# A change to a kernel

A Trainium2 kernel in raw Bass. Each change is traced through the code before it is run; then its result is given, and at the end why.

## The inputs

The reference program's inputs, by name, type and shape:

~~~text
L0_attn_x: float32 [2, 1024, 128]
L0_attn_Wq: float32 [128, 128]
L0_attn_Wk: float32 [128, 128]
L0_attn_Wv: float32 [128, 128]
L0_attn_Wo: float32 [128, 128]
L0_attn_lambda_q1: float32 [4]
L0_attn_lambda_k1: float32 [4]
L0_attn_lambda_q2: float32 [4]
L0_attn_lambda_k2: float32 [4]
L0_attn_subln_g: float32 [8]
L0_ffn_ln_w: float32 [128]
L0_ffn_Wg: float32 [128, 8]
L0_ffn_bg: float32 [8]
L0_ffn_W1a: float32 [8, 128, 512]
L0_ffn_b1a: float32 [8, 512]
L0_ffn_W1b: float32 [8, 128, 512]
L0_ffn_b1b: float32 [8, 512]
L0_ffn_W2: float32 [8, 512, 128]
L0_ffn_b2: float32 [8, 128]
L1_attn_attention_mask: int32 [4, 256]
L1_attn_ln_attn_g: float32 [128]
L1_attn_ln_attn_b: float32 [128]
L1_attn_Wq: float32 [128, 128]
L1_attn_bq: float32 [128]
L1_attn_Wk: float32 [128, 128]
L1_attn_bk: float32 [128]
L1_attn_Wv: float32 [128, 128]
L1_attn_bv: float32 [128]
L1_attn_ln_conv_g: float32 [128]
L1_attn_ln_conv_b: float32 [128]
L1_attn_conv_w: float32 [128, 32, 4]
L1_attn_conv_b: float32 [128]
L1_attn_ln_boom_g: float32 [128]
L1_attn_ln_boom_b: float32 [128]
L1_attn_Wb: float32 [512, 128]
L1_attn_bb: float32 [512]
L1_attn_Wu: float32 [128, 512]
L1_attn_bu: float32 [128]
L1_ffn_router_w: float32 [128, 16]
L1_ffn_router_b: float32 [16]
L1_ffn_w_gate: float32 [16, 128, 176]
L1_ffn_w_up: float32 [16, 128, 176]
L1_ffn_w_down: float32 [16, 176, 128]
L1_ffn_sw_gate: float32 [128, 176]
L1_ffn_sw_up: float32 [128, 176]
L1_ffn_sw_down: float32 [176, 128]
~~~

## The kernel

This version passes the check below. Parts that the changes do not touch are left out, as marked.

~~~python
import math
from contextlib import ExitStack
import concourse.bass as bass
from concourse import mybir
F32 = mybir.dt.float32
BF16 = mybir.dt.bfloat16
I32 = mybir.dt.int32
U32 = mybir.dt.uint32
ALU = mybir.AluOpType
ACT = mybir.ActivationFunctionType
AX = mybir.AxisListType.X
P = 128
NB, S = 2, 1024
N = NB * S
NT = N // P
QT = S // P
C = 512
NC = N // C
TPC = C // P
NH, HD = 16, 4
VD = 2 * HD + 1
NG = NB * 8
GB = 3
RH = 32
# ... lines 25 to 30 stand in the diff
OUT_POS = 5
CREDIT = 3
STEPS = 16
MAX_PER_STEP = (3, 2, 2, 2, 3, 2, 2, 2, 3, 2, 2, 2, 3, 2, 0, 0)
OUT_STEP = 2
E0, F0 = 8, 512
E1, F1 = 16, 176
# ... lines 38 to 40 left out
CP = -(-CAP // CR)
# ... lines 42 to 46 left out
R_B1A, R_B1B, R_BB, R_BQKV = 0, 4 * E0, 8 * E0, 8 * E0 + 4
R_GB = R_BQKV + 3
R_LNW, R_SUBLN = R_GB + 6, R_GB + 7
R_N = R_SUBLN + 1
# ... lines 51 to 54 left out
def program(nc, ctx, a, out):
    def sb(name, shape, dt=F32):
        return ctx.enter_context(nc.sbuf_tensor(name, shape, dt))
    def sem(name):
        return ctx.enter_context(nc.semaphore(name))
    ident = sb("ident", [P, P])
# ... lines 61 to 66 stand in the diff
    zeros = XS[:].rearrange("p t d -> p (t d)")[:, N - 2 * N // 4:N]
    XT = sb("XT", [P, N])
# ... lines 69 to 76 stand in the diff
    lams = sb("lams", [P, 8])
    gfac = sb("gfac", [P, 1])
    VR = sb("VR", [R_N, P])
    VC = sb("VC", [P, R_N])
    wo = sb("wo", [P, P])
    wg0 = sb("wg0", [P, E0])
    bg0 = sb("bg0", [P, E0])
    b2 = sb("b2", [E0, P])
    rev0 = sb("rev0", [P, E0])
# ... lines 86 to 90 left out
    rw = sb("rw", [P, E1])
    rbb = sb("rbb", [P, E1])
# ... lines 93 to 100 left out
    with ExitStack() as first:
        def sa(name, shape, dt=F32):
            return first.enter_context(nc.sbuf_tensor(name, shape, dt))
        wq2 = sa("wq2", [P, 4, P])
        cosT = sa("cosT", [P, S])
        sinT = sa("sinT", [P, S])
        ra = sa("ra", [P, 2, C])
        rb = sa("rb", [P, 2, C])
        parts = sa("parts", [P, 2, 3, N], BF16)
        ones_rows = sa("ones_rows", [NG * 4, 2, S], BF16)
        KM = [sa(f"KM{u}", [P, 4, S], BF16) for u in range(GB)]
        QG = [sa(f"QG{u}", [P, S], BF16) for u in range(GB)]
        Q2 = [sa(f"Q2{u}", [P, S], BF16) for u in range(GB)]
        VG = [sa(f"VG{u}", [P, QT, 2, VD]) for u in range(GB)]
        V = sa("V", [P, QT, NB * NH, VD])
        E = [sa(f"E{u}", [P, 4, C]) for u in range(3)]
        mx = [sa(f"mx{u}", [P, QT, 4]) for u in range(GB)]
        TM = sa("TM", [P, QT, 4, RH], BF16)
# ... lines 119 to 124 stand in the diff
    Lb = sb("Lb", [P, NT, E1])
    oh = sb("oh", [P, 2, NT, E1])
    top = sb("top", [P, 8, NT])
    WE = sb("WE", [P, NT, E0])
    WET = sb("WET", [E0, N])
# ... lines 130 to 134 left out
    gs = sb("gs", [P, 2, C])
    G = sb("G", [P, 2, 4, C])
    HT = sb("HT", [P, NB, S + 3])
    QF = sb("QF", [P, N])
    KF = sb("KF", [P, N])
    VF = sb("VF", [P, N])
    X0 = sb("X0", [P, NT, P])
    cwm = sb("cwm", [P, 4, P])
    cwt = sb("cwt", [P, 4, P])
    w3t = sb("w3t", [P, 3, P])
    wbt = sb("wbt", [P, 4, P])
# ... lines 146 to 160 left out
    XE = VF[:, 0:EB * CR * RW].rearrange("p (b r w) -> p b r w", b=EB, r=CR)
# ... lines 162 to 164 left out
    HS = sb("HS", [FT, 2, C])
    H = sb("H", [FT, 2, 2, C])
    YE = KF[:, 0:EB * CR * P].rearrange("p (b r d) -> p b r d", b=EB, r=CR)
    YG = G[:].rearrange("p u f c -> p (u f c)").rearrange("p (t k d) -> p t k d", k=2, d=P)
    SM = [ctx.enter_context(nc.psum_tensor(f"SM{i}", [P, 2 * C], F32)) for i in range(2)]
    ST = [ctx.enter_context(nc.psum_tensor(f"ST{i}", [P, C], F32)) for i in range(3)]
    PV = ctx.enter_context(nc.psum_tensor("PVp", [P, C], F32))
    BK = [SM[0][:, 0:C], SM[0][:, C:2 * C], SM[1][:, 0:C], SM[1][:, C:2 * C],
          ST[0][:, :], ST[1][:, :], ST[2][:, :], PV[:, :]]
    qrows = nc.dram_tensor("qrows", [NG, 4, RH, S], BF16, kind="Internal").ap()
    krows = nc.dram_tensor("krows", [NG, 4, RH, S], BF16, kind="Internal").ap()
    xslots = nc.dram_tensor("xslots", [SLOTS, RW], F32, kind="Internal").ap()
    orows = nc.dram_tensor("orows", [2 * N, P], F32, kind="Internal").ap()
    in_x, in_w, in_tab, in_v, in_ffn, in_mix, in_moe = (sem(n) for n in (
        "in_x", "in_w", "in_tab", "in_v", "in_ffn", "in_mix", "in_moe"))
    const_set = sem("const_set")
# ... lines 181 to 192 left out
    s_ready, s_taken = sem("s_ready"), sem("s_taken")
# ... lines 194 to 197 left out
    var_ready, std_ready = sem("var_ready"), sem("std_ready")
    tok_ready = sem("tok_ready")
    tr_ready, tr_taken = sem("tr_ready"), sem("tr_taken")
    mo_ready, mo_taken = sem("mo_ready"), sem("mo_taken")
    fm_ready = sem("fm_ready")
    r0_ready, r0_exp, we_ready = sem("r0_ready"), sem("r0_exp"), sem("we_ready")
# ... lines 204 to 211 left out
    up_ready, gelu_done = sem("up_ready"), sem("gelu_done")
    lg_ready, prob_exp, prob_sub = sem("lg_ready"), sem("prob_exp"), sem("prob_sub")
# ... lines 214 to 221 left out
    qkv_ready, qkv_taken, pool_done = sem("qkv_ready"), sem("qkv_taken"), sem("pool_done")
# ... lines 223 to 225 left out
    result_ready, stored = sem("result_ready"), sem("stored")
# ... lines 227 to 234 left out
    def use(g, pos):
        return 33 + 34 * g + pos
    @block.sync
    def _(sp):
# ... lines 239 to 241 left out
        sp.dma_start(ident[:], a["ident"]).then_inc(in_x, 16)
# ... lines 243 to 248 left out
        sp.dma_start(VR[R_SUBLN:R_SUBLN + 1, :].rearrange("o (h d) -> o h d", h=NH),
                     a["subln_g"].partition_broadcast(NH).unsqueeze(0)).then_inc(in_v, 16)
        for r, n in ((R_B1A, "b1a"), (R_B1B, "b1b")):
            sp.dma_start(VR[r:r + 4 * E0, :], a[n].rearrange("e (f p) -> (e f) p", p=P)).then_inc(in_v, 16)
        sp.dma_start(VR[R_BB:R_BB + 4, :], a["bb"].rearrange("(f p) -> f p", p=P)).then_inc(in_v, 16)
        for r, n in ((R_BQKV, "bq"), (R_BQKV + 1, "bk"), (R_BQKV + 2, "bv"), (R_GB, "ln_conv_g"),
                     (R_GB + 1, "ln_conv_b"), (R_GB + 2, "ln_attn_g"), (R_GB + 3, "ln_attn_b"),
                     (R_GB + 4, "ln_boom_g"), (R_GB + 5, "ln_boom_b"), (R_LNW, "ln_w")):
            sp.dma_start(VR[r:r + 1, :], a[n].unsqueeze(0)).then_inc(in_v, 16)
        sp.wait_ge(const_set, 2)
        for rws, dst in ((2, qrows), (0, krows)):
# ... lines 260 to 262 left out
            else:
                sp.dma_start(dst.rearrange("g a r t -> (g a) r t")[:, 0:2, :], ones_rows[:]).then_inc(pads_stored, 16)
# ... lines 265 to 287 left out
        sp.dma_start(wg0[:], a["Wg"]).then_inc(in_ffn, 16)
        sp.dma_start(bg0[:], a["bg"].partition_broadcast(P)).then_inc(in_ffn, 16)
        sp.dma_start(rev0[:], a["rev0"].partition_broadcast(P)).then_inc(in_ffn, 16)
        sp.dma_start(b2[:], a["b2"]).then_inc(in_ffn, 16)
# ... lines 292 to 298 left out
        sp.dma_start(rw[:], a["router_w"]).then_inc(in_moe, 16)
        sp.dma_start(rowid[:], a["rowid"]).then_inc(in_moe, 16)
        for dst, n in ((rbb[:], "router_b"), (rev1[:], "rev1"), (base1[:], "base1"), (seg[:], "seg")):
            sp.dma_start(dst, a[n].partition_broadcast(P)).then_inc(in_moe, 16)
# ... lines 303 to 306 left out
        sp.dma_start(xslots.rearrange("(e p r) d -> p e (r d)", e=E1, p=P),
                     empty.unsqueeze(1).to_broadcast([P, E1, CR * RW])).then_inc(zeroed, 16)
# ... lines 309 to 312 left out
        sp.wait_ge(pv_step, (NG - GB) * STEPS + CREDIT)
        load_group(0, NG - 1)
        sp.wait_ge(tok_ready, NC)
# ... lines 316 to 354 left out
        for t in range(0, NT, 4):
            sp.wait_ge(result_ready, t // 4 + 1)
            sp.dma_start(ov[:, t:t + 4, :], XS[:, t:t + 4, :]).then_inc(stored, 16)
        sp.wait_ge(stored, 16 * NT // 4)
    @block.gpsimd
    def _(pool):
# ... lines 361 to 364 left out
        pool.memset(V[:, :, :, 2 * HD:VD], 1.0).then_inc(const_set, 1)
        pool.wait_ge(const_set, 2)
# ... lines 367 to 377 left out
        pool.wait_ge(pv_step, (NG - GB) * STEPS + CREDIT)
        pool.tensor_copy(VG[0][:], V[:, :, 2 * (NG - 1):2 * NG, :]).then_inc(vg_ready, 1)
# ... lines 380 to 394 left out
        with pool.Fori(0, E1 // EB) as i:
            for b in range(EB):
                pool.wait_ge(ye_taken, i * EB + (b + 3))
                pool.sem_inc(rows_weighed, 1)
                for r in range(CR):
                    pool.indirect_dma_start(
                        orows[:, :], bass.IndirectOffsetOnAxis(ap=oid[0:CP, b, r:r + 1].bitcast(U32), axis=0),
                        YE[0:CP, b, r, :], None, bounds_check=2 * N - 1, oob_is_err=False).then_inc(y_scattered[b], 16)
    @block.tensor
    def _(pe):
        pe.wait_ge(const_set, 2)
# ... lines 406 to 411 left out
        pe.transpose(BK[7][:, 0:R_N], VR[:], ident[0:R_N, 0:R_N]).then_inc(vec_ready, 1)
# ... lines 413 to 415 left out
        pe.sem_inc(pv_step, CREDIT)
# ... lines 417 to 431 left out
        def max_scores(v, k, pos, g):
            qt, aa = divmod(k, 4)
            slot = (1 + pos) % 2
            pe.wait_ge(s_taken, use(g, pos) + 1)
# ... lines 436 to 439 left out
        def max_rows(g, pos):
            slot = (1 + pos) % 2
            pe.wait_ge(tm_ready, g + 2)
            pe.wait_ge(s_taken, use(g, pos) + 1)
# ... lines 444 to 447 left out
        def turn_outputs(g, pos, phase):
            slot = (1 + pos) % 2
            pe.wait_ge(pv_evac, 2 * g + 1)
            pe.wait_ge(s_taken, use(phase, pos) + 1)
# ... lines 452 to 454 left out
        def group(g, u, round_, last):
# ... lines 456 to 460 left out
            def scores(s, aa):
                half, kt = divmod(s, QT)
                pe.wait_ge(exp_done, g * (4 * STEPS) + (4 * s + aa + 1))
                if s == 0 and aa == 0:
                    pe.wait_ge(s_taken, use(g, 0) + 2)
                pe.matmul(ST[(u + s + aa) % 3][:], KM[u][:, aa, P * kt:P * (kt + 1)],
                          Q2[u][:, C * half:C * (half + 1)], start=True, stop=True).then_inc(st_ready, 1)
            def outputs(s):
                half, kt = divmod(s, QT)
# ... lines 470 to 474 left out
                for aa in range(4):
                    ins = pe.matmul(PV[RH * aa:RH * aa + VD, :], VG[u][:, kt, aa // 2, :],
                                    E[(u + s) % 3][:, aa, :], start=(kt == 0), stop=(kt == QT - 1))
# ... lines 478 to 500 left out
        for k in range(4 * QT):
            max_scores(0, k, k - 33 + 34, -1)
        max_rows(-1, 4 * QT + 1)
        with pe.Fori(0, (NG - 1) // GB) as i:
            for u in range(GB):
# ... lines 506 to 530 stand in the diff
                ins = pe.transpose(BK[c][0:E0, P * k:P * (k + 1)], WE[:, TPC * c + k, :], ident[:])
            ins.then_inc(wet_ready, 1)
        for c in range(NC):
            pe.wait_ge(wet_taken, c + 1)
            for k in range(TPC):
                t = TPC * c + k
                ins = pe.matmul(BK[4 + c][:, P * k:P * (k + 1)], WET[:, P * t:P * (t + 1)], b2[:], start=True, stop=True)
            ins.then_inc(mo_ready, 1)
        pe.wait_ge(mo_taken, 2 * NC)
        pe.sem_inc(y_ready, 2)
        with pe.Fori(0, E0 // 2) as i:
            def up0(u, c, f):
                j = 16 * u + 4 * c + f
                pe.wait_ge(g_done, i * 32 + (j + 1))
                for y, w in ((0, w1a), (1, w1b)):
                    ins = pe.matmul(BK[2 * (j % 2) + y], w[:, u, P * f:P * (f + 1)], XT[:, C * c:C * (c + 1)],
                                    start=True, stop=True)
                ins.then_inc(ab_ready, 1)
            def down0(n):
# ... lines 550 to 552 left out
                for k in range(TPC):
# ... lines 554 to 566 left out
        pe.wait_ge(cwm_ready, 1)
        for bank, src, n in ((4, cwm, 4), (5, w3, 3), (6, wb, 4), (7, wu, 4)):
            if bank < 6:
                pe.wait_ge(acc_done, 32 + 5)
# ... lines 571 to 580 stand in the diff
                    lo = P * (t % QT) + tap
# ... lines 582 to 621 stand in the diff
                ins = pe.matmul(BK[2 * (j_parity(j)) + y][0:FT, 0:n], w(y), x, start=True, stop=True)
            ins.then_inc(gu_ready, 1)
        def shared_down(c):
            pe.wait_ge(h_done, 2 * c + 4)
            pe.wait_ge(shared_taken, c + 1)
            for k in range(TPC):
# ... lines 628 to 637 left out
        for c in range(NC):
            for f in range(2):
                up1(2 * c + f, XT[:, C * c:C * (c + 1)], C, lambda y, f=f: swg[:, y, FT * f:FT * (f + 1)])
# ... lines 641 to 643 left out
        def turn1(b, loads, e):
            pe.wait_ge(slots_loaded[b], loads)
            pe.wait_ge(xe_taken, e + 1)
            for r in range(CR):
                ins = pe.transpose(BK[6 + b % 2][:, CP * r:CP * (r + 1)], XE[0:CP, b, r, 0:P], ident[0:CP, 0:CP])
# ... lines 649 to 682 left out
    def _(act):
        chain = Chain(act, act_step)
        for c in range(NC):
            act.wait_ge(xT_ready, c + 1)
            act.copy(XT[:, C * c:C * (c + 1)], BK[c]).then_inc(xT_copied, 1)
        act.wait_ge(vec_ready, 1)
        act.copy(VC[:], BK[7][:, 0:R_N]).then_inc(vec_copied, 1)
        act.wait_ge(const_set, 2)
        act.wait_ge(lam_sum, 1)
        act.activation(lams[:, 2:4], lams[:, 0:2], ACT.Exp).then_inc(lam_exp, 1)
        for c in range(NC):
            act.wait_ge(v_ready, c + 1)
            b, kt = c // 2, TPC * (c % 2)
            act.copy(V[:, kt:kt + TPC, NH * b:NH * (b + 1), 0:2 * HD],
                     BK[2 * c].rearrange("p (k h d) -> p k h d", k=TPC, h=NH)).then_inc(v_copied, 1)
        act.wait_ge(zeroed, 16)
        act.sem_inc(exp_done, CREDIT)
        def evacuate(g, half):
            act.wait_ge(pv_step, g * STEPS + (QT * (half + 1) + CREDIT))
            act.copy(PVs[:, C * half:C * (half + 1)], PV[:]).then_inc(pv_evac, 1)
        def group(g, u, last):
            for s in range(STEPS):
# ... lines 705 to 711 left out
                if s == QT:
                    act.wait_ge(s_ready, g * 34 + (33 + OUT_POS + 1) if not last else use(NG - 1, 0) + 1)
                    evacuate(g, 0)
        with act.Fori(0, (NG - 1) // GB) as i:
            for u in range(GB):
# ... lines 717 to 750 stand in the diff
            act.wait_ge(wet_ready, c + 1)
            act.copy(WET[:, C * c:C * (c + 1)], BK[c][0:E0, :]).then_inc(wet_taken, 1)
        with act.Fori(0, E0 // 2) as i:
            for u in range(2):
                act.wait_ge(wec_ready, 2 * i + (u + 1))
                for c in range(NC):
                    for f in range(4):
                        j = 16 * u + 4 * c + f
                        act.wait_ge(ab_ready, i * 32 + (j + 1))
                        act.activation(gs[:, j % 2, :], BK[2 * (j % 2)], ACT.Silu,
                                       bias=B1c[:, u, f:f + 1]).then_inc(silu_done, 1)
        act.wait_ge(tw_ready, 4)
# ... lines 763 to 780 stand in the diff
            for f in range(4):
# ... lines 782 to 789 stand in the diff
        act.activation(Lb[:], La[:], ACT.Exp).then_inc(prob_exp, 1)
        for k in range(2):
            ins = act.copy(XI[:, :, k, 0:P], X[:])
        ins.then_inc(xi_ready, 1)
# ... lines 794 to 800 left out
        def weigh1(b, uses, e):
            act.wait_ge(ye_ready, e + 1)
            act.wait_ge(y_scattered[b], uses * (16 * CR) + 16)
            for r in range(CR):
                ins = act.activation(YE[0:CP, b, r, :], BK[4 + b % 2][0:CP, P * r:P * (r + 1)], ACT.Copy,
                                     scale=slotw[0:CP, b, r:r + 1])
# ... lines 807 to 809 left out
            for u in range(EB):
                silu1(i * EB + (u + 1))
                weigh1(u, i, i * EB + u)
        for e in range(E1 - EB + 1, E1):
# ... lines 814 to 820 stand in the diff
        dve.memset(KM[0][:], 0.0)
        dve.memset(PVs[:], 0.0)
        chain(dve.memset(XS[:], 0.0))
# ... lines 824 to 830 stand in the diff
        for w in range(2):
            src = wqkv[:, w, :].rearrange("p (g a d) -> p g a d", g=8, a=4)
            dst = wq2[:, 2 * w, :].rearrange("p (a g d) -> p g a d", a=4, g=8)
            swp = wq2[:, 2 * w + 1, :].rearrange("p (a g d) -> p g a d", a=4, g=8)
            scale = HD ** -0.5 if w == 0 else 1.0
            dve.tensor_scalar(dst, src, scale, None, ALU.mult)
            s5 = src.rearrange("p g a (h t) -> p g a h t", t=2)
            d5 = swp.rearrange("p g a (h t) -> p g a h t", t=2)
            for t in range(2):
                for aa in range(4):
                    ins = dve.tensor_scalar(d5[:, :, aa, :, t], s5[:, :, aa, :, 1 - t], scale, None, ALU.mult)
# ... lines 842 to 844 left out
        for j in range(2):
            dve.tensor_tensor(lamp[:, j, :], lamv[:, 2 * j, :], lamv[:, 2 * j + 1, :], ALU.mult)
        chain(dve.tensor_scalar(gfac[:], VC[:, R_SUBLN:R_SUBLN + 1], 1.0 - LAMBDA_INIT, None, ALU.mult))
        dve.reduce_sum(lams[:, 0:2], lamp[:], AX).then_inc(lam_sum, 1)
        dve.tensor_scalar(wo[:], wqkv[:, 3, :], gfac[:], None, ALU.mult)
        dve.wait_ge(in_tab, 32)
        for j in range(2 * NC):
            c, w = divmod(j, 2)
            tab = slice(C * (c % 2), C * (c % 2 + 1))
            r, q = ra[:, j % 2, :], rb[:, j % 2, :]
            out_ = [parts[:, w, p, C * c:C * (c + 1)] for p in range(3)]
            dve.wait_ge(qk_ready, j + 1)
            dve.tensor_tensor(r, BK[2 * (j % 4)], cosT[:, tab], ALU.mult)
            ins = dve.tensor_tensor(q, BK[2 * (j % 4) + 1], sinT[:, tab], ALU.mult)
            ins.then_inc(qk_taken, 1)
            dve.wait_ge(qk_taken, j + 1)
            chain(dve.tensor_tensor(r, r, q, ALU.add))
            chain(dve.tensor_copy(out_[0], r))
            chain(dve.tensor_tensor(r, r, out_[0], ALU.subtract))
            chain(dve.tensor_copy(out_[1], r))
            dve.tensor_tensor(out_[2], r, out_[1], ALU.subtract).then_inc(parts_ready, 1)
        dve.wait_ge(lam_exp, 1)
        dve.scalar_tensor_tensor(lams[:, 4:5], lams[:, 3:4], -LAMBDA_INIT, lams[:, 2:3], ALU.add, ALU.subtract)
        dve.wait_ge(const_set, 2)
        dve.wait_ge(v_copied, NC)
        dve.sem_inc(s_taken, 2)
        def take_max(v, k, pos, g):
            qt, aa = divmod(k, 4)
            dve.wait_ge(s_ready, use(g, pos) + 1)
            dve.reduce_max(mx[v][:, qt, aa:aa + 1], SM[(1 + pos) % 2][:], AX).then_inc(s_taken, 1)
        def take_rows(g, v, pos):
            dve.wait_ge(s_taken, use(g, pos) + 2)
            dve.tensor_scalar(TM[:, :, :, 0], mx[v][:], -1.0, None, ALU.mult).then_inc(m_hi, 1)
            dve.wait_ge(m_hi, g + 2)
            dve.scalar_tensor_tensor(TM[:, :, :, 1], mx[v][:], -1.0, TM[:, :, :, 0],
                                     ALU.mult, ALU.subtract).then_inc(tm_ready, 1)
            dve.wait_ge(s_ready, use(g, pos) + 1)
            dve.tensor_tensor(Q2[v][:], SM[(1 + pos) % 2][:], QG[v][:], ALU.add).then_inc(s_taken, 1)
        def take_outputs(g, pos, phase):
            dve.wait_ge(s_ready, use(phase, pos) + 1)
            dve.tensor_copy(OT[:, :, bass.ds(g, 1), :, :].rearrange("p q g a v -> p q (g a) v"),
                            SM[(1 + pos) % 2][:].rearrange("p (q a r) -> p q a r", q=QT, a=4)[:, :, :, 0:VD])\
                .then_inc(s_taken, 1)
# ... lines 888 to 898 left out
        for k in range(4 * QT):
            take_max(0, k, k + 1, -1)
        take_rows(-1, 0, 4 * QT + 1)
        with dve.Fori(0, (NG - 1) // GB) as i:
            for u in range(GB):
# ... lines 904 to 965 stand in the diff
            return v_.unsqueeze(2).to_broadcast([P, NT, e])
        def top2(L, rev, sa_, sb_, e):
            src = L
            for k in range(2):
                chain(dve.tensor_reduce(top[:, 2 * k, :], src, AX, ALU.max))
                chain(dve.tensor_tensor(sa_, src, each(top[:, 2 * k, :], e), ALU.is_equal))
                chain(dve.tensor_tensor(sa_, sa_, row(rev), ALU.mult))
                chain(dve.tensor_reduce(top[:, 2 * k + 1, :], sa_, AX, ALU.max))
                chain(dve.tensor_tensor(oh[:, k, :, 0:e], sa_, each(top[:, 2 * k + 1, :], e), ALU.is_equal))
# ... lines 975 to 991 stand in the diff
        dve.wait_ge(r0_exp, 1)
        chain(dve.tensor_scalar(top[:, 6, :], top[:, 5, :], 1.0, None, ALU.add))
        chain(dve.reciprocal(top[:, 7, :], top[:, 6, :]))
        chain(dve.tensor_tensor(top[:, 6, :], top[:, 7, :], top[:, 5, :], ALU.mult))
# ... lines 996 to 1002 stand in the diff
            def gate0(u, c, f):
                j = 16 * u + 4 * c + f
                dve.wait_ge(silu_done, i * 32 + (j + 1))
                if f == 0:
                    dve.wait_ge(y_ready, i * 8 + (4 * u + c + 1))
                dve.scalar_tensor_tensor(G[:, c % 2, f, :], BK[2 * (j % 2) + 1], VC[:, bass.ds(8 * i + (R_B1B + 4 * u + f), 1)],
                                         gs[:, j % 2, :], ALU.add, ALU.mult).then_inc(g_done, 1)
            def sum0(n):
                u, c = divmod(n, 4)
# ... lines 1012 to 1014 left out
                for k in range(TPC):
                    t = TPC * c + k
                    ins = dve.scalar_tensor_tensor(X[:, t, :], BK[4 + n % 2][:, P * k:P * (k + 1)],
                                                   WEc[:, u, t:t + 1], X[:, t, :], ALU.mult, ALU.add)
# ... lines 1019 to 1027 left out
        dve.memset(HT[:, :, 0:3], 0.0)
        dve.memset(onesS[:], 1.0)
        dve.memset(onesb[:], 1.0)
        chain(dve.memset(cwm[:], 0.0))
        dve.wait_ge(in_mix, 16 * 9)
        for q in range(4):
# ... lines 1034 to 1047 stand in the diff
            chain(dve.tensor_tensor_scan(TMP[:, r], onesS[:], QF[:, r], 0.0, ALU.mult, ALU.add))
            chain(dve.tensor_tensor(TMP[:, r], TMP[:, r], invp[:], ALU.mult))
            chain(dve.tensor_tensor(TMP[:, r], TMP[:, r], KF[:, r], ALU.mult))
# ... lines 1051 to 1067 stand in the diff
        chain(dve.reduce_sum(top[:, 1, :], Lb[:], AX))
        chain(dve.reciprocal(top[:, 2, :], top[:, 1, :]))
        chain(dve.tensor_tensor(La[:], Lb[:], each(top[:, 2, :], E1), ALU.mult))
        top2(La[:], rev1[:], prod[:], Lb[:], E1)
        chain(dve.tensor_tensor(self_[:].rearrange("p e t -> p t e"), oh[:, 0], oh[:, 1], ALU.add))
        chain(dve.tensor_tensor_scan(cumf[:].rearrange("p e t -> p (e t)"), seg[:],
                                     self_[:].rearrange("p e t -> p (e t)"), 0.0, ALU.mult, ALU.add))
        dve.tensor_copy(selb[:], self_[:])
        dve.tensor_copy(ltrib[:], ltri[:])
        dve.tensor_tensor(cumb[:], cumf[:], self_[:], ALU.subtract).then_inc(sel_ready, 1)
        chain(dve.tensor_tensor(top[:, 4, :], top[:, 0, :], top[:, 2, :], ALU.add))
        chain(dve.tensor_scalar(top[:, 4, :], top[:, 4, :], 1e-9, None, ALU.add))
        chain(dve.reciprocal(top[:, 5, :], top[:, 4, :]))
        dve.tensor_tensor(XI[:, :, 0, P], top[:, 0, :], top[:, 5, :], ALU.mult)
        dve.tensor_tensor(XI[:, :, 1, P], top[:, 2, :], top[:, 5, :], ALU.mult)
        dve.tensor_copy(XI[:, :, :, P + 1], rowid[:])
        dve.sem_inc(h_done, 2)
# ... lines 1085 to 1087 left out
        chain(dve.tensor_tensor(posx[:, 0], pos, row(base1[:]), ALU.add))
        chain(dve.scalar_tensor_tensor(posx[:, 0], posx[:, 1], float(FAR), posx[:, 0], ALU.mult, ALU.add))
        for k in range(2):
            chain(dve.tensor_tensor(prod[:], posx[:, 0], oh[:, k], ALU.mult))
            chain(dve.reduce_sum(fidx[:, k, :], prod[:], AX))
        dve.tensor_copy(idx[:].rearrange("p t k -> p k t"), fidx[:]).then_inc(idx_ready, 1)
        def gate_shared(c, f):
# ... lines 1095 to 1098 left out
            dve.tensor_tensor(H[:, c % 2, f, :], HS[:, f, :], BK[2 * f + 1][0:FT, :], ALU.mult).then_inc(h_done, 1)
        def shared_out(c):
            dve.wait_ge(shared_ready, c + 1)
            dve.tensor_tensor(XS[:, TPC * c:TPC * (c + 1), :], BK[4 + c % 2].rearrange("p (k d) -> p k d", d=P),
                              XS[:, TPC * c:TPC * (c + 1), :], ALU.add).then_inc(shared_taken, 1)
        dve.sem_inc(shared_taken, 2)
        chain(dve.tensor_scalar(XS[:], X[:], 2.0, None, ALU.mult))
# ... lines 1106 to 1114 left out
        def gate1(b, uses, e):
# ... lines 1116 to 1118 left out
            for f in range(2):
# ... lines 1120 to 1122 left out
                dve.tensor_tensor(H[:, b % 2, f, 0:CAPN], HS[:, f, 0:CAPN], BK[2 * f + 1][0:FT, 0:CAPN],
                                  ALU.mult).then_inc(h_done, 1)
# ... lines 1125 to 1128 left out
            for u in range(EB):
                b, e = (u + 1) % EB, i * EB + (u + 1)
                take_tokens1((b + 1) % EB, e + 1)
                gate1(b, i if u + 1 < EB else i + 1, e)
        for e in range(E1 - EB + 1, E1):
# ... lines 1134 to 1146 stand in the diff
    "subln_g": "L0_attn_subln_g", "ln_w": "L0_ffn_ln_w", "Wg": "L0_ffn_Wg", "bg": "L0_ffn_bg",
    "W1a": "L0_ffn_W1a", "b1a": "L0_ffn_b1a", "W1b": "L0_ffn_W1b", "b1b": "L0_ffn_b1b", "W2": "L0_ffn_W2",
    "b2": "L0_ffn_b2", "ln_attn_g": "L1_attn_ln_attn_g", "ln_attn_b": "L1_attn_ln_attn_b", "mWq": "L1_attn_Wq",
    "bq": "L1_attn_bq", "mWk": "L1_attn_Wk", "bk": "L1_attn_bk", "mWv": "L1_attn_Wv", "bv": "L1_attn_bv",
    "ln_conv_g": "L1_attn_ln_conv_g", "ln_conv_b": "L1_attn_ln_conv_b", "conv_w": "L1_attn_conv_w",
# ... lines 1152 to 1157 left out
def _constants(np):
    f = np.float32
    d = np.arange(P) % HD
    freq = f(1.0) / f(0.0001) ** (f(2.0) * np.arange(HD // 2, dtype=f) / f(HD))
    angle = np.arange(S, dtype=f)[None, :] * freq[d // 2][:, None]
    sign = np.where(d % 2 == 0, f(-1.0), f(1.0))[:, None]
    return {
        "ident": np.eye(P, dtype=f),
        "cos": np.cos(angle.astype(np.float64)).astype(f),
        "sin": np.sin(angle.astype(np.float64)).astype(f) * sign,
        "rev0": np.arange(E0, 0, -1).astype(f),
# ... lines 1169 to 1191 left out
~~~

## The check

Each version is built for the chip and then run in the instruction-level simulator with its race detector on. The run must end, and the outputs must be finite and agree with the reference within bounds. A version can fail by a data race, a semaphore race, a deadlock, NaN or inf, wrong values, a read of memory that it has not written, or a refusal by the build. The simulator fills memory that was never written with NaN and refuses most reads of bytes that still belong to an earlier tile. The race detector takes semaphore waits and drains, with what follows from them, as order. Queue order serves between TensorE's matmuls and transposes, except in the row-tile case below; on another engine it does not order a compute instruction's write after an earlier compute instruction's read, whatever the distance. It also counts as data races, when nothing orders them, two engines on one PSUM bank and 32-partition quadrant, reads included; two matmuls from different row tiles of one tiling mode into one bank and quadrant; and two Pool instructions in which different Q7 cores both read or both write the same 16 partitions, the cores being counted from each operand's start partition. A wait on an engine's compute instruction covers its earlier compute instructions. Most reads of SBUF or PSUM bytes last written under another tensor's name are refused, padding included.

## Change 1, to the kernel above

~~~diff
--- before.py
+++ after.py
@@ -25,6 +25,7 @@
 PAIRS_Q = (0, 0, 0, 1, 1, 2)
 PAIRS_K = (0, 1, 2, 0, 1, 0)
 EPS = 1e-5
+SEQ_ORDER = (0, 2, 1, 3)
 LAMBDA_INIT = 0.8 - 0.6 * math.exp(-0.3 * 12)
 FAR = 1 << 20
 EPS_FFN = 1.1920928955078125e-07
@@ -61,6 +62,7 @@
     identb = sb("identb", [P, P], BF16)
     eps5 = sb("eps5", [P, 1])
     epsf = sb("epsf", [P, 1])
+    eps55 = sb("eps55", [P, 1])
     X = sb("X", [P, NT, P])
     XS = sb("XS", [P, NT, P])
     empty = XS[:].rearrange("p t d -> p (t d)")[:, 0:CR * RW]
@@ -69,8 +71,8 @@
     TMP = sb("TMP", [P, N])
     stats = sb("stats", [P, NT, 6])
     mv = sb("mv", [P, NT, 2])
-    std = sb("std", [P, NT])
-    rstd = sb("rstd", [P, NT])
+    std = sb("std", [P, 2, NT])
+    rstd = sb("rstd", [P, 2, NT])
     wqkv = sb("wqkv", [P, 4, P])
     lamv = sb("lamv", [P, 4, HD])
     lamp = sb("lamp", [P, 2, HD])
@@ -119,6 +121,7 @@
         PVs = sa("PVs", [P, S])
         OT = sa("OT", [P, QT, NG + 1, 4, VD])
         rden = sa("rden", [P, QT * NG * 4])
+        ssq = sa("ssq", [P, QT * NG * 2])
         NRM = parts[:].rearrange("p w t n -> p (w t n)").bitcast(F32)[:, 0:QT * NG * 4 * 2 * HD]
     L0 = sb("L0", [P, NT, E0])
     La = sb("La", [P, NT, E1])
@@ -506,25 +509,35 @@
                 group(i * GB + u, u, i, False)
         group(NG - 1, 0, None, True)
         turn_outputs(NG, 1, NG - 1)
-        def turn(r, tile, bank0=0):
-            for c in range(NC):
-                pe.wait_ge(tok_ready, NC * r + c + 1)
-                for k in range(TPC):
-                    ins = pe.transpose(BK[bank0 + c][:, P * k:P * (k + 1)], tile(TPC * c + k), ident[:])
-                ins.then_inc(tr_ready, 1)
-        turn(0, lambda t: TMP[:, P * (2 * (t % QT) + t // QT):P * (2 * (t % QT) + t // QT + 1)])
-        for c in range(NC):
-            pe.wait_ge(fm_ready, c + 1)
+        def turn(r, n, c, tile, bank):
+            pe.wait_ge(tok_ready, NC * r + n + 1)
+            for k in range(TPC):
+                ins = pe.transpose(BK[bank][:, P * k:P * (k + 1)], tile(TPC * c + k), ident[:])
+            ins.then_inc(tr_ready, 1)
+        def project(n):
+            pe.wait_ge(fm_ready, n + 1)
+            c = SEQ_ORDER[n]
             for k in range(TPC):
                 t = TPC * c + k
                 ins = pe.matmul(BK[4 + c][:, P * k:P * (k + 1)], XT[:, P * t:P * (t + 1)], wo[:], start=True, stop=True)
             ins.then_inc(mo_ready, 1)
-        turn(1, lambda t: XS[:, t, :])
+        for n, c in enumerate(SEQ_ORDER):
+            turn(0, n, c, lambda t: TMP[:, P * (2 * (t % QT) + t // QT):P * (2 * (t % QT) + t // QT + 1)], c)
+            if n:
+                project(n - 1)
+        project(NC - 1)
+        def route0(n):
+            pe.wait_ge(fm_ready, NC + n + 1)
+            for k in range(TPC):
+                t = TPC * SEQ_ORDER[n] + k
+                ins = pe.matmul(BK[4][:, E0 * t:E0 * (t + 1)], XT[:, P * t:P * (t + 1)], wg0[:], start=True, stop=True)
+            ins.then_inc(r0_ready, 1)
         pe.wait_ge(in_ffn, 16 * 4)
-        pe.wait_ge(fm_ready, 2 * NC)
-        for t in range(NT):
-            ins = pe.matmul(BK[4][:, E0 * t:E0 * (t + 1)], XT[:, P * t:P * (t + 1)], wg0[:], start=True, stop=True)
-        ins.then_inc(r0_ready, 1)
+        for n, c in enumerate(SEQ_ORDER):
+            turn(1, n, c, lambda t: XS[:, t, :], c)
+            if n:
+                route0(n - 1)
+        route0(NC - 1)
         pe.wait_ge(we_ready, 1)
         for c in range(NC):
             for k in range(TPC):
@@ -571,10 +584,9 @@
             for j in range(n):
                 ins = pe.transpose(BK[bank][:, P * j:P * (j + 1)], src[:, j, :], ident[:])
             ins.then_inc(tw_ready, 1)
-        turn(2, lambda t: XS[:, t, :])
         pe.wait_ge(tw_taken, 4)
-        pe.wait_ge(fm_ready, 3 * NC)
-        for c in range(NC):
+        def conv(c):
+            pe.wait_ge(fm_ready, 2 * NC + c + 1)
             for k in range(TPC):
                 t = TPC * c + k
                 for tap in range(4):
@@ -582,40 +594,69 @@
                     ins = pe.matmul(BK[4 + c][:, P * k:P * (k + 1)], HT[:, t // QT, lo:lo + P], cwt[:, tap, :],
                                     start=(tap == 0), stop=(tap == 3))
             ins.then_inc(mo_ready, 1)
-        turn(3, lambda t: XS[:, t, :])
-        for j in range(3 * NC):
-            c, w = divmod(j, 3)
+        for c in range(NC):
+            turn(2, c, c, lambda t: XS[:, t, :], c)
+            if c:
+                conv(c - 1)
+        conv(NC - 1)
+        def qkv(c):
             pe.wait_ge(fm_ready, 3 * NC + c + 1)
-            if j >= 4:
-                pe.wait_ge(qkv_taken, j - 3)
-            else:
-                pe.wait_ge(mo_taken, 2 * NC + j + 1)
-            pe.matmul(BK[4 + j % 4], w3t[:, w, :], XT[:, C * c:C * (c + 1)], start=True, stop=True).then_inc(qkv_ready, 1)
+            for w in range(3):
+                j = 3 * c + w
+                if j >= 4:
+                    pe.wait_ge(qkv_taken, j - 3)
+                else:
+                    pe.wait_ge(mo_taken, 2 * NC + j + 1)
+                pe.matmul(BK[4 + j % 4], w3t[:, w, :], XT[:, C * c:C * (c + 1)], start=True, stop=True)\
+                    .then_inc(qkv_ready, 1)
+        for c in range(NC):
+            turn(3, c, c, lambda t: XS[:, t, :], c)
+            if c:
+                qkv(c - 1)
+        qkv(NC - 1)
         for c in range(NC):
             pe.wait_ge(pool_done, c // 2 + 1)
             for k in range(TPC):
                 t = TPC * c + k
                 ins = pe.transpose(BK[c][:, P * k:P * (k + 1)], QF[:, P * t:P * (t + 1)], ident[:])
             ins.then_inc(mo_ready, 1)
-        turn(4, lambda t: XS[:, t, :], 4)
-        for c in range(NC):
-            pe.wait_ge(fm_ready, 5 * NC)
-            for f in range(4):
-                j = 4 * c + f
-                pe.wait_ge(gelu_done, max(j - 3, 0))
-                pe.matmul(BK[j % 4], wbt[:, f, :], XT[:, C * c:C * (c + 1)], start=True, stop=True).then_inc(up_ready, 1)
+        def boom_up(c, f):
+            j = 4 * c + f
+            pe.wait_ge(fm_ready, 4 * NC + c + 1)
+            if j >= 4:
+                pe.wait_ge(gelu_done, j - 3)
+            else:
+                pe.wait_ge(mo_taken, 3 * NC + j + 1)
+            pe.matmul(BK[j % 4], wbt[:, f, :], XT[:, C * c:C * (c + 1)], start=True, stop=True).then_inc(up_ready, 1)
+        def boom_down(c):
             pe.wait_ge(gelu_done, 4 * c + 4)
             for k in range(TPC):
                 for f in range(4):
                     ins = pe.matmul(BK[4 + c][:, P * k:P * (k + 1)], G[:, c % 2, f, P * k:P * (k + 1)], wut[:, f, :],
                                     start=(f == 0), stop=(f == 3))
             ins.then_inc(mo_ready, 1)
-        turn(5, lambda t: X[:, t, :])
+        for c in range(NC):
+            turn(4, c, c, lambda t: XS[:, t, :], 4 + c)
+            if c >= 2:
+                boom_up(0, 2 * c - 4)
+                boom_up(0, 2 * c - 3)
+        for c in range(1, NC):
+            for f in range(4):
+                boom_up(c, f)
+            boom_down(c - 1)
+        boom_down(NC - 1)
+        def route1(c):
+            pe.wait_ge(fm_ready, 5 * NC + c + 1)
+            for k in range(TPC):
+                t = TPC * c + k
+                ins = pe.matmul(BK[4][:, E1 * t:E1 * (t + 1)], XT[:, P * t:P * (t + 1)], rw[:], start=True, stop=True)
+            ins.then_inc(lg_ready, 1)
         pe.wait_ge(in_moe, 16 * 10)
-        pe.wait_ge(fm_ready, 6 * NC)
-        for t in range(NT):
-            ins = pe.matmul(BK[6][:, E1 * t:E1 * (t + 1)], XT[:, P * t:P * (t + 1)], rw[:], start=True, stop=True)
-        ins.then_inc(lg_ready, 1)
+        for c in range(NC):
+            turn(5, c, c, lambda t: X[:, t, :], c)
+            if c:
+                route1(c - 1)
+        route1(NC - 1)
         def up1(j, x, n, w):
             pe.wait_ge(h_done, j + 1)
             for y in range(2):
@@ -717,34 +758,38 @@
                 group(i * GB + u, u, False)
         group(NG - 1, 0, True)
         evacuate(NG - 1, 1)
-        def turned(r, dst, scale=None, shift=None, bank0=0):
-            for c in range(NC):
-                act.wait_ge(tr_ready, NC * r + c + 1)
-                if scale is None:
-                    ins = act.copy(dst(c), BK[bank0 + c])
-                elif shift is None:
-                    ins = act.activation(dst(c), BK[bank0 + c], ACT.Copy, scale=scale)
-                else:
-                    ins = act.activation(dst(c), BK[bank0 + c], ACT.Identity, scale=scale, bias=shift)
-                ins.then_inc(fm_ready, 1)
+        def turned(r, n, c, dst, scale=None, shift=None, bank0=0):
+            act.wait_ge(tr_ready, NC * r + n + 1)
+            if scale is None:
+                ins = act.copy(dst(c), BK[bank0 + c])
+            elif shift is None:
+                ins = act.activation(dst(c), BK[bank0 + c], ACT.Copy, scale=scale)
+            else:
+                ins = act.activation(dst(c), BK[bank0 + c], ACT.Identity, scale=scale, bias=shift)
+            ins.then_inc(fm_ready, 1)
         def xt(c):
             return XT[:, C * c:C * (c + 1)]
-        calls = [0]
-        def deviation(src, eps):
+        calls = [1]
+        def deviation(c, second=None):
             calls[0] += 1
             act.wait_ge(var_ready, calls[0])
-            act.activation(std_of[calls[0]], src, ACT.Sqrt, bias=eps).then_inc(std_ready, 1)
-        std_of = {n: std[:] for n in range(1, 20)}
-        std_of[1] = rden[:, 0:NT * NH]
-        calls[0] = 1
+            t = slice(TPC * c, TPC * (c + 1))
+            if second is not None:
+                e, bias = second
+                act.activation(std[:, 1, t], mv[:, t, 1], ACT.Sqrt, bias=bias, scale=1.0 + e)
+            act.activation(std[:, 0, t], mv[:, t, 1], ACT.Sqrt, bias=eps5[:]).then_inc(std_ready, 1)
+        def norm_stage(r, order, dst, scale=None, shift=None, bank0=0, second=None):
+            for n, c in enumerate(order):
+                deviation(c, second)
+                if n:
+                    turned(r, n - 1, order[n - 1], dst, scale, shift, bank0)
+            turned(r, NC - 1, order[NC - 1], dst, scale, shift, bank0)
         act.wait_ge(var_ready, 1)
-        act.activation(rden[:, 0:NT * NH], rden[:, NT * NH:2 * NT * NH], ACT.Sqrt, bias=eps5[:],
+        act.activation(rden[:, 0:NT * NH], ssq[:], ACT.Sqrt, bias=eps5[:],
                        scale=1.0 / (2 * HD)).then_inc(std_ready, 1)
-        turned(0, xt)
-        deviation(mv[:, :, 1], eps5[:])
-        deviation(top[:, 0, :], epsf[:])
-        act.wait_ge(in_ffn, 16 * 4)
-        turned(1, xt, VC[:, R_LNW:R_LNW + 1])
+        for n, c in enumerate(SEQ_ORDER):
+            turned(0, n, c, xt)
+        norm_stage(1, SEQ_ORDER, xt, VC[:, R_LNW:R_LNW + 1], second=(EPS_FFN, epsf[:]))
         act.wait_ge(top_diff, 1)
         act.activation(top[:, 5, :], top[:, 4, :], ACT.Exp).then_inc(r0_exp, 1)
         for c in range(NC):
@@ -763,18 +808,16 @@
         for bank, dst, n in ((4, cwt, 4), (5, w3t, 3), (6, wbt, 4), (7, wut, 4)):
             act.copy(dst[:].rearrange("p j d -> p (j d)"), BK[bank][:, 0:P * n]).then_inc(tw_taken, 1)
         act.wait_ge(in_mix, 16 * 9)
-        deviation(mv[:, :, 1], eps5[:])
-        deviation(mv[:, :, 1], eps5[:])
-        turned(2, lambda c: HT[:, c // 2, 3 + C * (c % 2):3 + C * (c % 2 + 1)], VC[:, R_GB + 0:R_GB + 1], VC[:, R_GB + 1:R_GB + 2])
-        deviation(mv[:, :, 1], eps5[:])
-        turned(3, xt, VC[:, R_GB + 2:R_GB + 3], VC[:, R_GB + 3:R_GB + 4])
+        chunks = range(NC)
+        norm_stage(2, chunks, lambda c: HT[:, c // 2, 3 + C * (c % 2):3 + C * (c % 2 + 1)],
+                   VC[:, R_GB + 0:R_GB + 1], VC[:, R_GB + 1:R_GB + 2], second=(EPS, eps55[:]))
+        norm_stage(3, chunks, xt, VC[:, R_GB + 2:R_GB + 3], VC[:, R_GB + 3:R_GB + 4])
         for j in range(3 * NC):
             c, w = divmod(j, 3)
             act.wait_ge(qkv_ready, j + 1)
             act.activation((QF, KF, VF)[w][:, C * c:C * (c + 1)], BK[4 + j % 4], ACT.Identity,
                            bias=VC[:, R_BQKV + w:R_BQKV + w + 1]).then_inc(qkv_taken, 1)
-        deviation(mv[:, :, 1], eps5[:])
-        turned(4, xt, VC[:, R_GB + 4:R_GB + 5], VC[:, R_GB + 5:R_GB + 6], 4)
+        norm_stage(4, chunks, xt, VC[:, R_GB + 4:R_GB + 5], VC[:, R_GB + 5:R_GB + 6], 4)
         for c in range(NC):
             if c >= 2:
                 act.wait_ge(mo_ready, 4 * NC + c - 1)
@@ -782,8 +825,7 @@
                 j = 4 * c + f
                 act.wait_ge(up_ready, j + 1)
                 act.activation(G[:, c % 2, f, :], BK[j % 4], ACT.Gelu, bias=VC[:, R_BB + f:R_BB + f + 1]).then_inc(gelu_done, 1)
-        deviation(mv[:, :, 1], eps5[:])
-        turned(5, xt)
+        norm_stage(5, chunks, xt)
         act.sem_inc(xe_taken, 2)
         act.sem_inc(ye_taken, 2)
         act.wait_ge(prob_sub, 1)
@@ -814,7 +856,8 @@
             silu1(e)
             weigh1((e - 1) % EB, (e - 1) // EB, e - 1)
         weigh1(EB - 1, E1 // EB - 1, E1 - 1)
-        deviation(mv[:, :, 1], eps5[:])
+        for c in range(NC):
+            deviation(c)
     @block.vector
     def _(dve):
         chain = Chain(dve, dve_step)
@@ -824,7 +867,8 @@
         dve.memset(empty.rearrange("p (r w) -> p r w", r=CR)[:, :, P + 1], float(FAR))
         dve.memset(PV[:], 0.0)
         dve.memset(eps5[:], EPS)
-        dve.memset(epsf[:], EPS_FFN).then_inc(const_set, 1)
+        dve.memset(eps55[:], EPS * EPS)
+        dve.memset(epsf[:], EPS_FFN * EPS).then_inc(const_set, 1)
         dve.wait_ge(in_w, 16 * 4)
         dve.wait_ge(in_x, 16 * 5)
         dve.tensor_copy(identb[:], ident[:])
@@ -904,62 +948,71 @@
                 dve.wait_ge(kq_loaded[(u + 1) % GB], 80 * (i + (1 if (u + 1) % GB else 2)))
                 group(i * GB + u, u)
         take_outputs(NG - 1, 0, NG - 1)
+        def weigh_heads(lo, hi):
+            o = OT[:, :, 1 + lo:1 + hi, :, :].rearrange("p q g a v -> p q (g a) v")
+            rv = rden[:].rearrange("p (q m) -> p q m", q=QT)[:, :, 4 * lo:4 * hi]
+            chain(dve.reciprocal(rv, o[:, :, :, 2 * HD]))
+            r2 = rv.rearrange("p q (m s) -> p q m s", s=2)[:, :, :, 1]
+            chain(dve.tensor_scalar(r2, r2, lams[:, 4:5], None, ALU.mult))
+            nr = NRM.rearrange("p (q m d) -> p q m d", q=QT, d=8)[:, :, 4 * lo:4 * hi, :]
+            chain(dve.tensor_tensor(nr, o[:, :, :, 0:2 * HD],
+                                    rv.unsqueeze(3).to_broadcast([P, QT, 4 * (hi - lo), 8]), ALU.mult))
+            n2 = nr.rearrange("p q (m s) d -> p q m s d", s=2)
+            A = TMP[:].rearrange("p (q m d) -> p q m d", q=QT, d=8)[:, :, 2 * lo:2 * hi, :]
+            chain(dve.tensor_tensor(A, n2[:, :, :, 0, :], n2[:, :, :, 1, :], ALU.add))
+            chain(dve.tensor_tensor(n2[:, :, :, 0, :], A, A, ALU.mult))
+            return dve.reduce_sum(ssq[:].rearrange("p (q m) -> p q m", q=QT)[:, :, 2 * lo:2 * hi],
+                                  n2[:, :, :, 0, :], AX)
+        dve.wait_ge(s_taken, use(NG - 1, 0) + 3)
+        weigh_heads(0, NG - 1)
         take_outputs(NG, 1, NG - 1)
         dve.wait_ge(s_taken, use(NG - 1, 1) + 3)
-        och = OT[:, :, 1:NG + 1, :, :]
-        rv = rden[:].rearrange("p (q m) -> p q m", q=QT)
-        chain(dve.reciprocal(rv, och.rearrange("p q g a v -> p q (g a) v")[:, :, :, 2 * HD]))
-        r2 = rden[:].rearrange("p (m s) -> p m s", s=2)[:, :, 1]
-        chain(dve.tensor_scalar(r2, r2, lams[:, 4:5], None, ALU.mult))
-        for qt in range(QT):
-            n = NG * 4
-            ins = dve.tensor_tensor(
-                NRM[:, n * 8 * qt:n * 8 * (qt + 1)].rearrange("p (m d) -> p m d", d=8),
-                OT[:, qt, 1:NG + 1, :, :].rearrange("p g a v -> p (g a) v")[:, :, 0:2 * HD],
-                rden[:, n * qt:n * (qt + 1)].unsqueeze(2).to_broadcast([P, n, 8]), ALU.mult)
-        chain(ins)
-        n2 = NRM.rearrange("p (m s d) -> p m s d", s=2, d=8)
-        A = TMP[:].rearrange("p (m d) -> p m d", d=8)
-        chain(dve.tensor_tensor(A, n2[:, :, 0, :], n2[:, :, 1, :], ALU.add))
-        sq = NRM[:, 0:N].rearrange("p (m d) -> p m d", d=8)
-        chain(dve.tensor_tensor(sq, A, A, ALU.mult))
-        dve.reduce_sum(rden[:, NT * NH:2 * NT * NH], sq, AX).then_inc(var_ready, 1)
+        weigh_heads(NG - 1, NG).then_inc(var_ready, 1)
         dve.wait_ge(std_ready, 1)
         rms = rden[:, NT * NH:2 * NT * NH]
         chain(dve.reciprocal(rms, rden[:, 0:NT * NH]))
-        chain(dve.tensor_tensor(A, A, rms.unsqueeze(2).to_broadcast([P, NT * NH, 8]), ALU.mult))
-        dve.sem_inc(tok_ready, NC)
-        calls = [1]
-        def norm_stats(src, rms=None):
-            for t in range(NT):
-                ins = dve.bn_stats(stats[:, t, :], src[:, t, :])
-            chain(ins)
-            for t in range(NT):
-                ins = dve.bn_aggr(mv[:, t, :], stats[:, t, :])
-            calls[0] += 1
-            if rms is None:
+        for h in range(2):
+            m = slice(NT * NH // 2 * h, NT * NH // 2 * (h + 1))
+            A = TMP[:].rearrange("p (m d) -> p m d", d=8)[:, m, :]
+            chain(dve.tensor_tensor(A, A, rms[:, m].unsqueeze(2).to_broadcast([P, NT * NH // 2, 8]), ALU.mult))
+            dve.sem_inc(tok_ready, 2)
+        norms = [1]
+        def tiles(c):
+            return range(TPC * c, TPC * (c + 1))
+        def norm(src, outs, order, prepare=None, double=False):
+            def begin(c):
+                if prepare is not None:
+                    prepare(c)
+                for t in tiles(c):
+                    ins = dve.bn_stats(stats[:, t, :], src[:, t, :])
+                chain(ins)
+                for t in tiles(c):
+                    ins = dve.bn_aggr(mv[:, t, :], stats[:, t, :])
                 ins.then_inc(var_ready, 1)
-            else:
-                chain(ins)
-                chain(dve.tensor_tensor(rms, mv[:, :, 0], mv[:, :, 0], ALU.mult))
-                dve.tensor_tensor(rms, rms, mv[:, :, 1], ALU.add).then_inc(var_ready, 1)
-            dve.wait_ge(std_ready, calls[0])
-            chain(dve.reciprocal(rstd[:], std[:]))
-        def normalise(dst, src, signal=None):
-            for t in range(NT):
-                ins = dve.tensor_scalar(dst[:, t, :], src[:, t, :], mv[:, t, 0:1], rstd[:, t:t + 1],
-                                        ALU.subtract, ALU.mult)
-                if signal is not None and t % TPC == TPC - 1:
-                    ins.then_inc(signal, 1)
-            if signal is None:
-                chain(ins)
-        def add_out(dst, src, m, bank0=4):
-            for c in range(NC):
-                dve.wait_ge(mo_ready, m * NC + c + 1)
-                ins = dve.tensor_tensor(dst[:, TPC * c:TPC * (c + 1), :], BK[bank0 + c].rearrange("p (k d) -> p k d", d=P),
-                                        src[:, TPC * c:TPC * (c + 1), :], ALU.add)
-                ins.then_inc(mo_taken, 1)
-            dve.wait_ge(mo_taken, (m + 1) * NC)
+            def finish(c):
+                norms[0] += 1
+                dve.wait_ge(std_ready, norms[0])
+                ts = slice(TPC * c, TPC * (c + 1))
+                w = 2 if double else 1
+                chain(dve.reciprocal(rstd[:, 0:w, ts], std[:, 0:w, ts]))
+                for dst, which, signal in outs:
+                    for t in tiles(c):
+                        ins = dve.tensor_scalar(dst[:, t, :], src[:, t, :], mv[:, t, 0:1], rstd[:, which, t:t + 1],
+                                                ALU.subtract, ALU.mult)
+                    if signal is None:
+                        chain(ins)
+                    else:
+                        ins.then_inc(signal, 1)
+            for n, c in enumerate(order):
+                begin(c)
+                if n:
+                    finish(order[n - 1])
+            finish(order[NC - 1])
+        def add_chunk(dst, src, n, c, bank):
+            dve.wait_ge(mo_ready, n + 1)
+            dve.tensor_tensor(dst[:, TPC * c:TPC * (c + 1), :], BK[bank].rearrange("p (k d) -> p k d", d=P),
+                              src[:, TPC * c:TPC * (c + 1), :], ALU.add).then_inc(mo_taken, 1)
+            dve.wait_ge(mo_taken, n + 1)
         def row(v_, n=NT):
             return v_.unsqueeze(1).to_broadcast([P, n, v_.shape[-1]])
         def each(v_, e):
@@ -975,17 +1028,11 @@
                 if k == 0:
                     chain(dve.scalar_tensor_tensor(sb_, oh[:, 0, :, 0:e], -3.0e38, L, ALU.mult, ALU.add))
                     src = sb_
-        add_out(X, X, 0)
-        norm_stats(X)
-        normalise(X, X)
         for b in range(EB):
             dve.wait_ge(y_scattered[b], 16)
-        norm_stats(X, top[:, 0, :])
-        for t in range(NT):
-            ins = dve.tensor_scalar(XS[:, t, :], X[:, t, :], rstd[:, t:t + 1], None, ALU.mult)
-            if t % TPC == TPC - 1:
-                ins.then_inc(tok_ready, 1)
-        dve.wait_ge(r0_ready, 1)
+        norm(X, [(XS, 1, tok_ready), (X, 0, None)], SEQ_ORDER,
+             lambda c: add_chunk(X, X, SEQ_ORDER.index(c), c, 4 + c), True)
+        dve.wait_ge(r0_ready, NC)
         chain(dve.tensor_tensor(L0[:], BK[4][:, 0:NT * E0].rearrange("p (t e) -> p t e", e=E0), row(bg0[:]), ALU.add))
         top2(L0[:], rev0[:], La[:, :, 0:E0], Lb[:, :, 0:E0], E0)
         dve.tensor_tensor(top[:, 4, :], top[:, 2, :], top[:, 0, :], ALU.subtract).then_inc(top_diff, 1)
@@ -996,7 +1043,8 @@
         dve.tensor_tensor(La[:, :, 0:E0], oh[:, 0, :, 0:E0], each(top[:, 7, :], E0), ALU.mult)
         chain(dve.tensor_tensor(Lb[:, :, 0:E0], oh[:, 1, :, 0:E0], each(top[:, 6, :], E0), ALU.mult))
         dve.tensor_tensor(WE[:], La[:, :, 0:E0], Lb[:, :, 0:E0], ALU.add).then_inc(we_ready, 1)
-        add_out(X, X, 1)
+        for c in range(NC):
+            add_chunk(X, X, NC + c, c, 4 + c)
         dve.sem_inc(g_done, 2)
         dve.sem_inc(acc_done, 5)
         with dve.Fori(0, E0 // 2) as i:
@@ -1034,14 +1082,9 @@
             r = slice(32 * q, 32 * (q + 1))
             ins = dve.tensor_copy(cwm[r, :, r], cw[r, :, :].rearrange("p i t -> p t i"))
         ins.then_inc(cwm_ready, 1)
-        norm_stats(X)
-        normalise(X, X)
-        norm_stats(X)
-        normalise(XS, X, tok_ready)
+        norm(X, [(XS, 1, tok_ready), (X, 0, None)], range(NC), None, True)
         chain(dve.tensor_tensor(X0[:], X[:], row(rows[:, 0, :]), ALU.add))
-        add_out(X0, X0, 2)
-        norm_stats(X0)
-        normalise(XS, X0, tok_ready)
+        norm(X0, [(XS, 0, tok_ready)], range(NC), lambda c: add_chunk(X0, X0, 2 * NC + c, c, 4 + c))
         for b in range(NB):
             r = slice(S * b, S * (b + 1))
             dve.wait_ge(qkv_taken, 6 * (b + 1))
@@ -1051,17 +1094,13 @@
             chain(dve.tensor_tensor_scan(QF[:, r], onesS[:], TMP[:, r], 0.0, ALU.mult, ALU.add))
             chain(dve.tensor_tensor(QF[:, r], QF[:, r], invp[:], ALU.mult))
             dve.tensor_tensor(QF[:, r], QF[:, r], VF[:, r], ALU.mult).then_inc(pool_done, 1)
-        add_out(X0, X0, 3, 0)
-        norm_stats(X0)
-        normalise(XS, X0, tok_ready)
+        norm(X0, [(XS, 0, tok_ready)], range(NC), lambda c: add_chunk(X0, X0, 3 * NC + c, c, c))
         chain(dve.tensor_tensor(X[:], X[:], X0[:], ALU.add))
         chain(dve.tensor_tensor(X[:], X[:], row(rows[:, 1, :]), ALU.add))
-        add_out(X, X, 4)
-        norm_stats(X)
-        normalise(X, X, tok_ready)
+        norm(X, [(X, 0, tok_ready)], range(NC), lambda c: add_chunk(X, X, 4 * NC + c, c, 4 + c))
         dve.wait_ge(in_moe, 16 * 10)
-        dve.wait_ge(lg_ready, 1)
-        chain(dve.tensor_tensor(La[:], BK[6][:, 0:NT * E1].rearrange("p (t e) -> p t e", e=E1), row(rbb[:]), ALU.add))
+        dve.wait_ge(lg_ready, NC)
+        chain(dve.tensor_tensor(La[:], BK[4][:, 0:NT * E1].rearrange("p (t e) -> p t e", e=E1), row(rbb[:]), ALU.add))
         chain(dve.tensor_reduce(top[:, 0, :], La[:], AX, ALU.max))
         dve.tensor_tensor(La[:], La[:], each(top[:, 0, :], E1), ALU.subtract).then_inc(prob_sub, 1)
         dve.wait_ge(prob_exp, 1)
@@ -1134,13 +1173,12 @@
             if e + 1 < E1:
                 take_tokens1((e + 1) % EB, e + 1)
             gate1(e % EB, e // EB, e)
-        for c in range(NC):
+        def add_rows(c):
             dve.wait_ge(yg_loaded[c], 16)
             t = slice(TPC * c, TPC * (c + 1))
             for k in range(2):
                 chain(dve.tensor_tensor(XS[:, t, :], YG[:, t, k, :], XS[:, t, :], ALU.add))
-        norm_stats(XS)
-        normalise(XS, XS, result_ready)
+        norm(XS, [(XS, 0, result_ready)], range(NC), add_rows)
 _NAMES = {
     "x": "L0_attn_x", "Wq": "L0_attn_Wq", "Wk": "L0_attn_Wk", "Wv": "L0_attn_Wv", "Wo": "L0_attn_Wo",
     "lq1": "L0_attn_lambda_q1", "lk1": "L0_attn_lambda_k1", "lq2": "L0_attn_lambda_q2", "lk2": "L0_attn_lambda_k2",
~~~

### Trace

1. The hunks in order.
- SEQ_ORDER is added, and a 4-byte column `eps55`.
- `std` and `rstd` grow to [P,2,NT], and `ssq` of 256 floats joins the first stack.
- PE: `turn` goes per chunk, interleaved with `project`, `route0`, `conv`, `qkv`, `boom_up` and `route1`. The second router moves from BK[6] to BK[4]. r0_ready and lg_ready now count NC.
- ACT: `deviation(c)` per chunk, `norm_stage`, and optionally two Sqrts.
- DVE: memsets of eps55 and epsf, `weigh_heads` in two parts, `norm` with begin/finish, `add_chunk`. Two normalisations in a row are folded into one with two outputs.

2. Do the folded epsilons keep the values? The first pass gives variance v/(v+e). The second divides by sqrt(v/(v+e)+e2), so the total is sqrt(v(1+e2)+e2·e). ACT uses `scale=1.0 + e` with bias EPS*EPS or EPS_FFN*EPS. Both agree. The old FFN step added mean squared, which is near zero after normalisation. Index 0 stays the eps5 deviation, used for X.

3. Is the token order right for half h? TMP block is 2*(t%8)+t//8. Half 0 covers m 0..127, which is columns 0..1023, blocks 0..7, q 0..3 of both batches. Chunk 0 is t 0..3 (blocks 0,2,4,6) and chunk 2 is t 8..11 (blocks 1,3,5,7). SEQ_ORDER starts 0, 2, and `sem_inc(tok_ready, 2)` follows a chained instruction. After half 1 tok_ready is 4, the value SP waits for.

4. `weigh_heads(0, 15)` reads OT groups 1..15. `take_outputs(NG, 1, ...)` then writes OT index 16, which is disjoint. The rden ranges per q are 0..59 and then 60..63. A is TMP per q, m 0..29 and then 30..31. The reduction into ssq is ordered by the later var_ready. ACT writes rden 0..255 only after var_ready 1, when both parts have read it. Operands such as [P,8,60,8] have three free dimensions. The Trainium skill names tensor_tensor's layout as three 3-D patterns with the partitions carried separately, so they fit.

5. Counts of the deviations. ACT `calls` starts at 1, so the first waits for var_ready 2. DVE `norms` starts at 1, and its first finish waits for std_ready 2. Stage 1 on DVE runs begin 0, begin 2, finish 0, begin 1, finish 2, begin 3, finish 1, finish 3. ACT runs deviation 0, deviation 2, turned 0, deviation 1, turned 2 and so on. deviation 1 needs begin 1, which follows finish 0 and does not wait on turned 0. No cycle arises.

6. PSUM in stages 0 and 1. `project(n)` writes BK[4+c], mo_ready n+1, and `add_chunk` reads the same bank. `route0(0)` writes BK[4] after fm_ready 5, which needs tr_ready 5, hence tok_ready 5, hence DVE's read of BK[4] in begin(0). Later route0 writes stay in BK[4], while DVE reads banks 6, 5 and 7. DVE reads BK[4] after `wait_ge(r0_ready, NC)`.

7. Now the new body of `finish` in a double call: `norm(X, [(XS, 1, tok_ready), (X, 0, None)], SEQ_ORDER, ...)`. First trip, c=0. The first output issues four instructions: XS[:,0..3,:] reading X[:,0..3,:], the last with `ins.then_inc(signal, 1)`. Then the second output issues four writing X[:,0..3,:] in place. Is there a wait between XS's read of X[:,0,:] and the write of X[:,0,:]? The loop goes from `ins.then_inc(signal, 1)` straight to the next `for t in tiles(c)`. DVE does not wait on tok_ready, and `chain(ins)` comes only after the X writes. The last instruction before the pair with a wait is the chained reciprocal, which precedes both.

8. Could something else order that pair? std_ready was waited for earlier. The `wait_ge(r0_ready, NC)` that follows covers the XS writers, but only after the X writes. By the check's rule, queue order on the Vector engine does not order a write after an earlier read, whatever the distance. The distance here is four instructions. The Trainium skill's pipeline DRAIN is a start-to-start gap and not a fence, so it does not help.
 In the old code the in-place `normalise(X, X)` ended in a chain and came before the XS pass; XS's reads of X were followed by a cross-engine wait before X was written again. The fold reversed that order and lost the wait. The same pair occurs for chunks 2, 1 and 3, for instance X[:,8,:], and again in stage 2 with range(NC).

9. Are single-output norms in place safe? `(X, 0, tok_ready)` reads and writes the same slice in one instruction, and the bn_stats reads of X are covered by their chain. Yes.

10. Remaining places.
- conv(0): the last tile ends at HT column 3*128+3+128=515, and chunk 0 fills 3..514, so everything read is filled; chunk 1 needs chunk 0, already written.
- conv banks: `wait_ge(tw_taken, 4)` comes before conv writes BK[4..7].
- qkv: j 0..3 wait for mo_taken 9..12, and later ones for qkv_taken.
- boom: boom_up(0,2) and boom_up(0,3) wait for mo_taken 15 and 16. DVE's begin(3) gives 16 before finish(2). G slot 0 is rewritten at c=2 after mo_ready 17, which is boom_down(0).
- route1 writes BK[4] after fm_ready 21, behind add_chunk's read of BK[4]; columns 0..255 fit. `shared_down` waits for shared_taken, raised after DVE has read the logits.
- XS in stage 3: finish(0) follows mo_ready 9, which follows turn(2,0) on PE.
- eps55 is written before the const_set increment; ACT waits for const_set 2.

11. Weighing. Counts, banks and values hold where printed. The unordered pair of step 7 stands in straight-line code on every schedule: a read of X[:,t,:] by the XS instruction and a write of the same bytes by the next output's instruction, with no wait between. It is met first in the stage after the attention projection. The forecast is a data race reported on X.

Verdict before the run: it fails with a data race (chance of passing: 5 in 100).

### Result

The version deadlocked.

~~~text
DeadlockException: Deadlock detected!
simulate(): machine quiescent with 45 timeline(s) still parked — deadlock:
  core 0 I-3412: parked on SemWait { wait: SyncWait { sync_type: semaphore, id: 196, ant_name: Some("qkv_taken"), wait_mode: sem_ge_imm, wait_value: Some(1), wait_reg: None }, receive_overhead_ns: 29 }
  core 0 I-386: parked on SemWait { wait: SyncWait { sync_type: semaphore, id: 173, ant_name: Some("scattered"), wait_mode: sem_ge_imm, wait_value: Some(512), wait_reg: None }, receive_overhead_ns: 0 }
  core 0 I-5311: parked on SemWait { wait: SyncWait { sync_type: semaphore, id: 142, ant_name: Some("tr_ready"), wait_mode: sem_ge_imm, wait_value: Some(16), wait_reg: None }, receive_overhead_ns: 8 }
[cut]
~~~

## Trying a fix

In the cut message I-3412 waits for `qkv_taken` 1 and I-5311 for `tr_ready` 16. In PE's `qkv(1)`, j=4 waits for `qkv_taken` j-3 = 1. ACT raises `qkv_taken` only after `norm_stage(3, ...)`, whose last `turned` waits for 3*NC+3+1 = 16. The sixteenth increment is PE's `turn(3, 3, ...)`, queued behind `qkv(1)`. The added `qkv(c - 1)` inside the turn loop closes this cycle. All turns must precede any wait for `qkv_taken`. `qkv(0)` needs only `mo_taken`, so it stays interleaved; ACT's order needs no change. The boom stage already follows this pattern, and other interleaved stages wait for nothing behind ACT's norm loop. Separately, steps 7 and 8 name an unordered read and write of X in `finish`; chaining each output supplies that wait.

~~~diff
--- before.py
+++ after.py
@@ -612,7 +612,8 @@
         for c in range(NC):
             turn(3, c, c, lambda t: XS[:, t, :], c)
-            if c:
-                qkv(c - 1)
-        qkv(NC - 1)
+            if c == 1:
+                qkv(0)
+        for c in range(1, NC):
+            qkv(c)
         for c in range(NC):
             pe.wait_ge(pool_done, c // 2 + 1)
@@ -1000,8 +1001,7 @@
                         ins = dve.tensor_scalar(dst[:, t, :], src[:, t, :], mv[:, t, 0:1], rstd[:, which, t:t + 1],
                                                 ALU.subtract, ALU.mult)
-                    if signal is None:
-                        chain(ins)
-                    else:
-                        ins.then_inc(signal, 1)
+                    chain(ins)
+                    if signal is not None:
+                        dve.sem_inc(signal, 1)
             for n, c in enumerate(order):
                 begin(c)
~~~

PE now issues `turn(3, 3, ...)` before it needs `qkv_taken`, so ACT can leave its norm loop and drain the projections. Each output of `finish` completes before X is overwritten, and `sem_inc` after a chain already serves `tok_ready` elsewhere; its counts stay the same. The later boom, router and expert stages have not yet run in this version, and left-out lines there could hold another fault. The traced counts and banks make a pass likely. Chance of passing: 80 in 100.

The patched version passed the check.

The run confirms that the cycle is gone; it was not run on a chip. "All turns must precede" is too strong: draining projections inside ACT's norm loop would also do. `qkv(0)` also waits for `fm_ready` 13. Of the PE order in change 1 only `qkv(1)` moves, from before `turn(3, 3, ...)` to after it; `qkv(2)` already stood after it. The definition of `Chain` is in left-out lines, so that a chained output waits for its own completion is read from its uses. The chain is untested alone, and for single-output norms it adds order that steps 7 and 8 never asked for.

## Why change 1 failed

Each engine's waits hold back its later instructions, so a wait for a freed bank is safe only if the release needs nothing queued behind that wait. Before the change, `turn(3, ...)` issued every chunk ahead of j=0. A chip would hang too: the cycle does not depend on timing, and the Trainium skill's page on debugging hangs lists unsatisfiable semaphore waits as a usual cause.

The trace in hindsight. Step 10 stopped short: "qkv: j 0..3 wait for mo_taken 9..12, and later ones for qkv_taken." The counts are right, but the step never asked when `qkv_taken` is raised. Step 5 tested interleaving for a cycle only in stage 1, where ScalarE has no second product to drain. The unchanged ScalarE order, `norm_stage(3, ...)` and then the j loop, had to be set beside `if c: qkv(c - 1)`.

Steps 7 and 8 found no wait between the X read and the later in-place X write, and the printed lines show none. Step 11 forecast a race report from this, but the result shown was a deadlock in stage 3, after stages 1 and 2 had issued such pairs. The patched version orders the pair with a chain, so its pass does not settle whether the check would have reported it. The verdict was right that the version fails and wrong about how. Step 11's "Counts, banks and values hold where printed" passed over the cycle that those counts close.

To carry over. When one engine's loop is changed to interleave two stages that its consumer still handles one after the other, walk both issue orders together to each wait on that consumer (here the first that fails is j=4), and check that the consumer reaches its release without needing, directly or through another engine, a later instruction of the waiting engine.
